# A change to a kernel

A Trainium2 kernel in raw Bass. Each change is traced through the code before it is run; then its result is given, and at the end why.

## The inputs

The reference program's inputs, by name, type and shape:

~~~text
x: float32 [16, 256, 256]
ctx_1024: float32 [16, 256, 256]
g_xattn: float32 [1]
g_ffn: float32 [1]
L0_xattn_Wq: float32 [256, 256]
L0_xattn_bq: float32 [256]
L0_xattn_Wk: float32 [256, 256]
L0_xattn_bk: float32 [256]
L0_xattn_Wv: float32 [256, 256]
L0_xattn_bv: float32 [256]
L0_xattn_Wo: float32 [256, 256]
L0_xattn_bo: float32 [256]
L0_ffn_W_r: float32 [256, 256]
L0_ffn_W_k: float32 [256, 256]
L0_ffn_W_v: float32 [256, 256]
L0_ffn_mu_r: float32 [256]
L0_ffn_mu_k: float32 [256]
~~~

## The kernel

This version passes the check below. Parts that the changes do not touch are left out, as marked.

~~~python
import concourse.bass as bass
from concourse import mybir
from contextlib import ExitStack
def flamingo_block(nc, x, ctx_t, g_xattn, g_ffn, w_q, b_q, w_k, b_k, w_v, b_v, w_o, b_o,
                   w_r, w_kf, w_vf, mu_r, mu_k, out):
    F32, F32R, BF16 = mybir.dt.float32, mybir.dt.float32r, mybir.dt.bfloat16
    ALU, ACT, AX = mybir.AluOpType, mybir.ActivationFunctionType, mybir.AxisListType
    SP, PE = mybir.EngineType.SP, mybir.EngineType.PE
    DVE, ACTE, POOL = mybir.EngineType.DVE, mybir.EngineType.Activation, mybir.EngineType.Pool
    B, T, D = x.shape
    H = 16
    DH = D // H
    HALF = 64
    P = 128
    C = T // P
    FC = D // P
    GH = 4
    G = H // GH
    BAND = P + HALF
    UNITS = G * C
    PAD = P // GH
    SHIFT = 4 * DH
    MASKED = -3.0e38
    EPS = 1e-5
    LOOP_FROM, LOOP_TO = 5, B - 1
    LAST = B + 3
    x_v = x.rearrange("b (c p) d -> b p c d", p=P)
    ctx_v = ctx_t.rearrange("b (f p) t -> b p f t", p=P)
    out_v = out.rearrange("b (c p) d -> b p c d", p=P)
    q_scratch = nc.dram_tensor("q_scratch", [2, 2, D, T], F32, kind="Internal").ap()
    k_scratch = nc.dram_tensor("k_scratch", [2, 2, D, T], F32, kind="Internal").ap()
    es = ExitStack()
    with es:
        def sb(name, shape, dt=F32):
            return es.enter_context(nc.sbuf_tensor(name, shape, dt))
        def pairs(name, shape, dt=F32):
            return [sb(f"{name}{i}", shape, dt) for i in range(2)]
        def sem(name):
            return es.enter_context(nc.semaphore(name))
        W = {"k": w_k, "v": w_v, "q": w_q, "o": w_o, "r": w_r, "kf": w_kf, "vf": w_vf}
        NAMES = list(W)
        w_hi = {n: sb(f"w_hi_{n}", [P, FC, D], F32R) for n in NAMES}
        w_lo = {n: sb(f"w_lo_{n}", [P, FC, D], F32R) for n in NAMES}
        cols = sb("cols", [P, 5, FC])
        bq_scaled = sb("bq_scaled", [P, FC])
        bo_row = sb("bo_row", [P, D])
        bo_gated = sb("bo_gated", [P, D])
        gates = sb("gates", [P, 2])
        gate = sb("gate", [P, 2])
        half_gate = sb("half_gate", [P, 1])
        ident = sb("ident", [P, P])
        ident_b = sb("ident_b", [P, P], BF16)
        mask_f = sb("mask_f", [P, C, 2, BAND])
        mask_b = sb("mask_b", [P, C, 2 * BAND], BF16)
        neg_half = sb("neg_half", [P, C])
        q_tail = sb("q_tail", [P - SHIFT, 1, T])
        k_tail = sb("k_tail", [P - SHIFT, 1, T])
        x_in = pairs("x_in", [P, C, D])
        ctx_in = pairs("ctx_in", [P, FC, T])
        stats1, mv1, rstd1 = sb("stats1", [P, C, 6]), sb("mv1", [P, C, 2]), sb("rstd1", [P, C])
        var1 = sb("var1", [P, C])
        xn = sb("xn", [P, C, D])
        xnt_hi, xnt_lo = sb("xnt_hi", [P, FC, T], F32R), sb("xnt_lo", [P, FC, T], F32R)
        ctx_hi, ctx_lo = sb("ctx_hi", [P, FC, T], F32R), sb("ctx_lo", [P, FC, T], F32R)
        q_parts = sb("q_parts", [P, 2, FC, T], F32R)
# ... lines 66 to 81 left out
        x2n = sb("x2n", [P, C, D])
        x2t = sb("x2t", [P, FC, T + 1])
        step = sb("step", [P, FC, T])
        mr, mk = sb("mr", [P, FC, T]), sb("mk", [P, FC, T])
        mr_hi, mr_lo = sb("mr_hi", [P, FC, T], F32R), sb("mr_lo", [P, FC, T], F32R)
        mk_hi, mk_lo = sb("mk_hi", [P, FC, T], F32R), sb("mk_lo", [P, FC, T], F32R)
        gate_r = sb("gate_r", [P, C, D])
        k_relu, k_sq = sb("k_relu", [P, FC, T]), sb("k_sq", [P, FC, T])
        ka_hi, ka_lo = sb("ka_hi", [P, FC, T], F32R), sb("ka_lo", [P, FC, T], F32R)
        y = sb("y", [P, C, D])
        result = sb("result", [P, C, D])
        w_raw = dict(zip(NAMES, (x_res, x_bias, x2[0], x2[1], mr, mk, k_sq)))
        ps_scores = es.enter_context(nc.psum_tensor("ps_scores", [P, 2, 512], F32))
        ps_probs = es.enter_context(nc.psum_tensor("ps_probs", [P, 2, 512], F32))
        ps_pv = es.enter_context(nc.psum_tensor("ps_pv", [P, 512], F32))
        bank_x = es.enter_context(nc.psum_tensor("bank_x", [P, 512], F32))
        bank_y = es.enter_context(nc.psum_tensor("bank_y", [P, 512], F32))
        bank_z = es.enter_context(nc.psum_tensor("bank_z", [P, 512], F32))
        weights_in, small_in = sem("weights_in"), sem("small_in")
        gates_done, ident_done, const_done = sem("gates_done"), sem("ident_done"), sem("const_done")
        w_scaled, w_hi_done, w_lo_done = sem("w_scaled"), sem("w_hi_done"), sem("w_lo_done")
        mask_done, bias_done, tails_set = sem("mask_done"), sem("bias_done"), sem("tails_set")
        dve_settled, pool_settled = sem("dve_settled"), sem("pool_settled")
        x_loaded, ctx_loaded, res_loaded = sem("x_loaded"), sem("ctx_loaded"), sem("res_loaded")
        q_spilled, k_spilled = sem("q_spilled"), sem("k_spilled")
        q_stacked, k_stacked, stored = sem("q_stacked"), sem("k_stacked"), sem("stored")
        max_placed = [sem(f"max_placed{g}") for g in range(G)]
        (stats1_done, mv1_done, var1_done, rstd1_done, xn_done, xnt_ready, xnt_hi_done,
         xnt_lo_done) = (sem(n) for n in ("stats1_done", "mv1_done", "var1_done", "rstd1_done",
                                          "xn_done", "xnt_ready", "xnt_hi_done", "xnt_lo_done"))
        ctx_hi_done, ctx_lo_done = sem("ctx_hi_done"), sem("ctx_lo_done")
        q_ready, q_hi_done, q_lo_done = sem("q_ready"), sem("q_hi_done"), sem("q_lo_done")
        k_ready, k_hi_done, k_lo_done = sem("k_ready"), sem("k_hi_done"), sem("k_lo_done")
        v_ready, v_done = sem("v_ready"), sem("v_done")
        scores_ready = [sem(f"scores_ready{u}") for u in range(UNITS)]
        max_done = [sem(f"max_done{u}") for u in range(UNITS)]
        maxt_ready = [sem(f"maxt_ready{g}") for g in range(G)]
# ... lines 119 to 140 left out
        def wait(eng, s, b, per_batch=1):
            if not isinstance(b, int):
                eng.wait_ge(s, b * per_batch + per_batch)
            elif b >= 0:
                eng.wait_ge(s, (min(b, B - 1) + 1) * per_batch)
        def settle(eng, s):
            eng.sem_inc(s, 1)
        def at(a, b):
            return a[b] if isinstance(b, int) else a[bass.ds(b, 1)].rearrange("o p c d -> (o p) c d")
        def run(eng, iteration):
            for i in range(LOOP_FROM):
                iteration(i, i % 2)
            with eng.Fori(LOOP_FROM, LOOP_TO - 1, 2) as i:
                iteration(i, LOOP_FROM % 2)
                iteration(i + 1, (LOOP_FROM + 1) % 2)
            for i in range(LOOP_TO, LAST):
                iteration(i, i % 2)
        def has(b):
            return not isinstance(b, int) or 0 <= b < B
        def probs_unit(i, slot):
            return (slot + UNITS // 2) % UNITS, (i - 1 if slot >= UNITS // 2 else i - 2)
        def pv_unit(i, slot):
            return probs_unit(i, slot - 1) if slot else probs_unit(i - 1, UNITS - 1)
        block = es.enter_context(nc.Block())
        @block.sync
        def _(sp):
            for n, col in enumerate((b_q, b_k, b_v, mu_r, mu_k)):
                sp.dma_start(cols[:, n, :], col).then_inc(small_in, 16)
            sp.dma_start(gates[:, 0:1], g_xattn.to_broadcast([P, 1])).then_inc(small_in, 16)
            sp.dma_start(gates[:, 1:2], g_ffn.to_broadcast([P, 1])).then_inc(small_in, 16)
            sp.dma_start(bo_row[:], b_o.to_broadcast([P, D])).then_inc(small_in, 16)
            def load_x(b, p):
                wait(sp, xn_done, b - 2)
                sp.dma_start(x_in[p][:], at(x_v, b)).then_inc(x_loaded, 16)
            def load_ctx(b, p):
                wait(sp, ctx_lo_done, b - 2)
                sp.dma_start(ctx_in[p][:], at(ctx_v, b)).then_inc(ctx_loaded, 16)
            load_x(0, 0)
            load_ctx(0, 0)
            for n in NAMES:
                sp.dma_start(w_raw[n][:], W[n].rearrange("(f p) d -> p f d", p=P)).then_inc(weights_in, 16)
            sp.wait_ge(const_done, 2)
            for stack, tail in ((q_stack, q_tail), (k_stack, k_tail)):
                for p in range(2):
                    sp.dma_start(stack[p][SHIFT:P, :, :].bitcast(F32),
                                 tail[:].to_broadcast([P - SHIFT, H, T])).then_inc(tails_set, 16)
            sp.wait_ge(tails_set, 64)
            def spill_k(b, p):
                wait(sp, k_lo_done, b)
                wait(sp, k_stacked, b - 2, 64)
                sp.dma_start(k_scratch[p].rearrange("s (f r) t -> r s f t", f=FC),
                             k_parts[:].bitcast(F32)).then_inc(k_spilled, 16)
            def stack_k(b, p):
                wait(sp, k_spilled, b, 16)
                wait(sp, shifted_ready[UNITS - 1], b - 2)
                for n, part in enumerate((0, 0, 1, 1)):
                    sp.dma_start(k_stack[p][DH * n:DH * n + DH, :, :].bitcast(F32),
                                 k_scratch[p, part].rearrange("(h d) t -> d h t", d=DH)
                                 ).then_inc(k_stacked, 16)
            def spill_q(b, p):
                wait(sp, q_lo_done, b)
                wait(sp, q_stacked, b - 2, 80)
                sp.dma_start(q_scratch[p].rearrange("s (f r) t -> r s f t", f=FC),
                             q_parts[:].bitcast(F32)).then_inc(q_spilled, 16)
            def stack_q(b, p):
                wait(sp, q_spilled, b, 16)
                wait(sp, shifted_ready[UNITS - 1], b - 2)
                for n, part in enumerate((0, 1, 0, 1)):
                    sp.dma_start(q_stack[p][DH * n:DH * n + DH, :, :].bitcast(F32),
                                 q_scratch[p, part].rearrange("(h d) t -> d h t", d=DH)
                                 ).then_inc(q_stacked, 16)
                sp.dma_start(q_stack[p][SHIFT:SHIFT + 2, :, :].bitcast(F32),
                             q_tail[0:2, :, :].to_broadcast([2, H, T])).then_inc(q_stacked, 16)
            def place_max(b, p, g):
                wait(sp, maxt_lo_done[g], b)
                for part in range(2):
                    sp.dma_start(q_stack[p][SHIFT + part:SHIFT + part + 1, GH * g:GH * g + GH, :]
                                 .rearrange("o h (c t) -> o (h c) t", c=C).bitcast(F32),
                                 neg_max[:, g, part, :].bitcast(F32)).then_inc(max_placed[g], 16)
            def load_res(b):
                wait(sp, bias_added, b - 1)
                sp.dma_start(x_res[:], at(x_v, b)).then_inc(res_loaded, 16)
            def store(b):
                wait(sp, result_done, b)
                sp.dma_start(at(out_v, b), result[:]).then_inc(stored, 16)
            def iteration(i, p):
                if isinstance(i, int) and i == 2:
                    sp.wait_ge(w_lo_done, len(NAMES))
                if has(i - 2):
                    place_max(i - 2, p, 3)
                if has(i + 1):
                    load_x(i + 1, 1 - p)
                if has(i - 2):
                    load_res(i - 2)
                if has(i - 1):
                    place_max(i - 1, 1 - p, 0)
                if has(i):
                    spill_k(i, p)
                if has(i - 1):
                    place_max(i - 1, 1 - p, 1)
                if has(i):
                    stack_k(i, p)
                    spill_q(i, p)
                    stack_q(i, p)
                if has(i + 1):
                    load_ctx(i + 1, 1 - p)
                if has(i - 1):
                    place_max(i - 1, 1 - p, 2)
                if has(i - 3):
                    store(i - 3)
            run(sp, iteration)
            sp.wait_ge(stored, 16 * B)
        @block.tensor
        def _(pe):
            def product(dst, lhs, rhs, n):
                terms = [(l, r, f) for l, r in ((0, 0), (1, 0), (0, 1)) for f in range(n)]
                for k, (l, r, f) in enumerate(terms):
                    last = nc.tensor.matmul(dst, lhs(l, f), rhs(r, f), start=(k == 0),
                                            stop=(k == len(terms) - 1))
                return last
            def natural(bank, acts, w):
                for c in range(C):
                    last = product(bank[:, c * D:(c + 1) * D],
                                   lambda l, f: acts[l][:, f, c * P:(c + 1) * P],
                                   lambda r, f: (w_hi, w_lo)[r][w][:, f, :], FC)
                return last
            def transposed(bank, acts, w):
                for o in range(FC):
                    last = product(bank[:, o * T:(o + 1) * T],
                                   lambda l, f: (w_hi, w_lo)[l][w][:, f, o * P:(o + 1) * P],
                                   lambda r, f: acts[r][:, f, :], FC)
                return last
            def transpose_tokens(bank, src):
                for f in range(FC):
                    for c in range(C):
                        last = nc.tensor.transpose(bank[:, f * T + c * P:f * T + (c + 1) * P],
                                                   src[:, c, f * P:(f + 1) * P], ident[:])
                return last
            def scores(b, p, u):
                g, c = divmod(u, C)
                if u == 0:
                    wait(pe, k_stacked, b, 64)
                    wait(pe, q_stacked, b, 80)
                    wait(pe, max_done[UNITS - 1], b - 1)
                else:
                    wait(pe, max_done[u - 1], b)
                for j in range(GH):
# ... lines 288 to 297 left out
            def shifted(b, p, u):
                g, c = divmod(u, C)
                wait(pe, max_placed[g], b, 32)
                if u == 0:
                    wait(pe, exp_done[UNITS - 1], b - 1)
                else:
                    wait(pe, exp_done[u - 1], b)
                for j in range(GH):
# ... lines 306 to 312 left out
            def max_transpose(b, p, g, bank):
                wait(pe, max_done[C * g + C - 1], b)
                nc.tensor.transpose(bank[0:GH * C, 0:P],
                                    row_max[p][:, g, :, :].rearrange("q h c -> q (h c)"),
                                    ident[:]).then_inc(maxt_ready[g], 1)
            def pv(b, p, u):
                g, c = divmod(u, C)
                wait(pe, band_done[u], b)
                if u == 0:
                    wait(pe, v_done, b)
                if c == 0:
                    if g:
                        wait(pe, pv_out[g - 1], b)
                    else:
                        wait(pe, pv_out[G - 1], b - 1)
                for j in range(GH):
                    last = nc.tensor.matmul(ps_pv[PAD * j:PAD * (j + 1), c * HALF:c * HALF + BAND],
                                            v_aug[p][:, c, GH * g + j, :], probs[u % 4][:, j, :],
                                            start=(c == 0), stop=(c == C - 1), skip_group_check=True,
                                            tile_position=(0, PAD * j))
                last.then_inc(pv_done[u], 1)
            def iteration(i, p):
                a, b1, b2, b3 = i, i - 1, i - 2, i - 3
                if isinstance(i, int) and i == 2:
                    pe.wait_ge(w_lo_done, len(NAMES))
                for slot in range(UNITS):
                    if has(b1):
                        scores(b1, 1 - p, slot)
                    u, bu = probs_unit(i, slot)
                    if has(bu):
                        shifted(bu, p if slot < UNITS // 2 else 1 - p, u)
                    if slot == 0 and has(b2):
                        wait(pe, att_lo_done, b2 - 1)
                        max_transpose(b2, p, 3, bank_y)
                    if slot == 0 and has(b1):
                        wait(pe, y_done, b3 - 1)
                        natural(bank_x, (ctx_hi, ctx_lo), "v").then_inc(v_ready, 1)
                    if slot == 1 and has(b3):
                        wait(pe, x2n_done, b3)
                        wait(pe, maxt_lo_done[3], b2)
                        transpose_tokens(bank_y, x2n).then_inc(x2t_ready, 1)
                    if slot == 2 and has(b1):
                        wait(pe, x2_done, b3)
                        max_transpose(b1, 1 - p, 0, bank_z)
                    if slot == 2 and has(a):
                        wait(pe, xn_done, a)
                        wait(pe, v_done, b1)
                        transpose_tokens(bank_x, xn).then_inc(xnt_ready, 1)
                    if slot == 3 and has(a):
                        wait(pe, ctx_lo_done, a)
                        wait(pe, xnt_lo_done, a)
                        transposed(bank_x, (ctx_hi, ctx_lo), "k").then_inc(k_ready, 1)
                    if slot == 4 and has(b1):
                        wait(pe, maxt_lo_done[0], b1)
                        max_transpose(b1, 1 - p, 1, bank_z)
                    if slot == 4 and has(b3):
                        wait(pe, mr_lo_done, b3)
                        wait(pe, x2t_done, b3)
                        natural(bank_y, (mr_hi, mr_lo), "r").then_inc(r_ready, 1)
                    if slot == 4 and has(a):
                        wait(pe, k_lo_done, a)
                        transposed(bank_x, (xnt_hi, xnt_lo), "q").then_inc(q_ready, 1)
                    if slot == 5 and has(b3):
                        wait(pe, mk_lo_done, b3)
                        wait(pe, q_lo_done, a)
                        transposed(bank_x, (mk_hi, mk_lo), "kf").then_inc(kf_ready, 1)
                    if slot == 5 and has(b2):
                        wait(pe, pv_out[G - 1], b2)
                        wait(pe, r_done, b3)
                        wait(pe, maxt_lo_done[1], b1)
                        for c, bank in enumerate((bank_y, bank_z)):
                            for g in range(G):
                                last = nc.tensor.transpose(bank[:, g * P:(g + 1) * P],
                                                           heads_t[:, g, c * P:(c + 1) * P], ident[:])
                            last.then_inc(heads_ready[c], 1)
                    if slot == 6 and has(b1):
                        wait(pe, k_relu_done, b3)
                        max_transpose(b1, 1 - p, 2, bank_x)
                    if slot == 6 and has(b2):
                        wait(pe, heads_done[1], b2)
                        transpose_tokens(bank_y, heads).then_inc(att_ready, 1)
                    if slot == 7 and has(b2):
                        wait(pe, att_lo_done, b2)
                        natural(bank_z, (att_hi, att_lo), "o").then_inc(o_ready, 1)
                    if slot == 7 and has(b3):
                        wait(pe, ka_lo_done, b3)
                        wait(pe, maxt_lo_done[2], b1)
                        natural(bank_x, (ka_hi, ka_lo), "vf").then_inc(vf_ready, 1)
                    u, bu = pv_unit(i, slot)
                    if has(bu):
                        pv(bu, p if slot <= UNITS // 2 else 1 - p, u)
            pe.wait_ge(ident_done, 3)
            pe.wait_ge(mask_done, 3)
            pe.wait_ge(tails_set, 64)
            pe.wait_ge(w_lo_done, 3)
            run(pe, iteration)
        @block.scalar
        def _(act):
            act.wait_ge(small_in, 16 * 8)
            nc.scalar.activation(gate[:], gates[:], ACT.Tanh).then_inc(gates_done, 1)
            def split_ctx(b, p):
                wait(act, ctx_loaded, b, 16)
                wait(act, v_ready, b - 1)
                nc.scalar.activation(ctx_hi[:], ctx_in[p][:], ACT.Copy).then_inc(ctx_hi_done, 1)
            def hi(src, dst, bias, ready, used, done, b):
                wait(act, ready, b)
                wait(act, used[0], b - 1, used[1])
                for f in range(FC):
                    last = nc.scalar.activation(dst[:, f, :], src[:, f * T:(f + 1) * T],
                                                ACT.Identity, bias=bias[:, f:f + 1])
                last.then_inc(done, 1)
            def exponent(b, u):
                wait(act, shifted_ready[u], b)
                if u >= 4:
                    wait(act, pv_done[u - 4], b)
                else:
                    wait(act, pv_done[u + 4], b - 1)
                nc.scalar.activation(probs[u % 4][:].rearrange("p (a e) q -> p a (e q)", a=2),
                                     ps_probs[:, :, 0:2 * BAND], ACT.Exp).then_inc(exp_done[u], 1)
            def max_hi(b, g, bank):
                wait(act, maxt_ready[g], b)
                wait(act, max_placed[g], b - 1, 32)
                nc.scalar.activation(neg_max[:, g, 0, :], bank[0:GH * C, 0:P], ACT.Copy,
                                     scale=-1.0).then_inc(maxt_hi_done[g], 1)
            def iteration(i, p):
                a, b1, b2, b3 = i, i - 1, i - 2, i - 3
                if isinstance(i, int) and i == 2:
                    act.wait_ge(w_lo_done, len(NAMES))
                for slot in range(UNITS):
                    u, bu = probs_unit(i, slot)
# ... lines 443 to 446 left out
                    if slot == 0 and has(b1):
                        wait(act, v_ready, b1)
                        wait(act, pv_done[UNITS - 1], b1 - 2)
                        nc.scalar.activation(v_aug[1 - p][:, :, :, 0:DH],
                                             bank_x[:].rearrange("p (c h d) -> p c h d", c=C, h=H),
                                             ACT.Copy).then_inc(v_done, 1)
                    if slot == 1 and has(a):
                        split_ctx(a, p)
                    if slot == 1 and has(b3):
                        wait(act, x2t_ready, b3)
                        wait(act, mk_done, b3 - 1)
                        nc.scalar.activation(x2t[:, :, 1:T + 1],
                                             bank_y[:].rearrange("p (f t) -> p f t", f=FC),
                                             ACT.Copy).then_inc(x2t_done, 1)
                    if slot == 2 and has(b1):
                        max_hi(b1, 0, bank_z)
                    if slot == 2 and has(a):
                        wait(act, xnt_ready, a)
                        wait(act, q_ready, a - 1)
                        nc.scalar.activation(xnt_hi[:].rearrange("p f t -> p (f t)"), bank_x[:],
                                             ACT.Copy).then_inc(xnt_hi_done, 1)
                    if slot == 3 and has(a):
                        hi(bank_x, k_parts[:, 0], cols[:, 1, :], k_ready, (k_spilled, 16),
                           k_hi_done, a)
                    if slot == 4 and has(b1):
                        max_hi(b1, 1, bank_z)
                    if slot == 4 and has(b3):
                        wait(act, r_ready, b3)
                        wait(act, y_done, b3 - 1)
                        nc.scalar.activation(gate_r[:].rearrange("p c d -> p (c d)"), bank_y[:],
                                             ACT.Tanh, scale=0.5).then_inc(r_done, 1)
                    if slot == 4 and has(a):
                        hi(bank_x, q_parts[:, 0], bq_scaled, q_ready, (q_spilled, 16), q_hi_done, a)
                    if slot == 5 and has(b3):
                        wait(act, kf_ready, b3)
                        wait(act, k_sq_done, b3 - 1)
                        nc.scalar.activation(k_relu[:].rearrange("p f t -> p (f t)"), bank_x[:],
                                             ACT.Relu).then_inc(k_relu_done, 1)
                    if slot == 6 and has(b1):
                        max_hi(b1, 2, bank_x)
                    if slot == 6 and has(b2):
                        hi(bank_y, att_hi, cols[:, 2, :], att_ready, (o_ready, 1), att_hi_done, b2)
                    u, bu = pv_unit(i, slot)
                    if has(bu) and u % C == C - 1:
                        g = u // C
                        wait(act, pv_done[u], bu)
                        if g == 0:
                            wait(act, heads_ready[1], bu - 1)
                        nc.scalar.activation(heads_t[:, g, :], ps_pv[:, 0:T],
                                             ACT.Copy).then_inc(pv_out[g], 1)
            act.wait_ge(const_done, 2)
            act.wait_ge(bias_done, 2)
            run(act, iteration)
        @block.vector
        def _(dve):
            dve.wait_ge(small_in, 16 * 8)
            nc.vector.tensor_scalar(bq_scaled[:], cols[:, 0, :], DH ** -0.5, None,
                                    ALU.mult).then_inc(bias_done, 1)
            dve.wait_ge(gates_done, 1)
            nc.vector.tensor_scalar(bo_gated[:], bo_row[:], gate[:, 0:1], None,
                                    ALU.mult).then_inc(bias_done, 1)
            nc.vector.tensor_scalar(half_gate[:], gate[:, 1:2], 0.5, None,
                                    ALU.mult).then_inc(bias_done, 1)
            dve.wait_ge(weights_in, 16 * len(NAMES))
            dve.wait_ge(bias_done, 3)
            nc.vector.tensor_scalar(w_raw["q"][:], w_raw["q"][:], DH ** -0.5, None, ALU.mult)
            nc.vector.tensor_scalar(w_raw["o"][:], w_raw["o"][:], gate[:, 0:1], None, ALU.mult)
            nc.vector.tensor_scalar(w_raw["vf"][:], w_raw["vf"][:], half_gate[:], None,
                                    ALU.mult).then_inc(w_scaled, 1)
            dve.wait_ge(w_scaled, 1)
            for n in NAMES:
                nc.vector.tensor_copy(w_hi[n][:], w_raw[n][:]).then_inc(w_hi_done, 1)
            for n, name in enumerate(NAMES):
                dve.wait_ge(w_hi_done, n + 1)
                nc.vector.tensor_tensor(w_lo[name][:], w_raw[name][:], w_hi[name][:],
                                        ALU.subtract).then_inc(w_lo_done, 1)
            def statistics(src, stats, mv, stats_sem, mv_sem, b):
                for c in range(C):
                    last = nc.vector.bn_stats(stats[:, c, :], src[:, c, :])
                last.then_inc(stats_sem, 1)
                wait(dve, stats_sem, b)
                settle(dve, dve_settled)
                for c in range(C):
                    last = nc.vector.bn_aggr(mv[:, c, :], stats[:, c:c + 1, :])
                last.then_inc(mv_sem, 1)
            def normalise(dst, src, mv, rstd):
                for c in range(C):
                    last = nc.vector.tensor_scalar(dst[:, c, :], src[:, c, :], mv[:, c, 0:1],
                                                   rstd[:, c:c + 1], ALU.subtract, ALU.mult)
                return last
            def lo(src, hi_part, dst, bias, done, b):
                for f in range(FC):
                    last = nc.vector.scalar_tensor_tensor(
                        out=dst[:, f, :], in0=src[:, f * T:(f + 1) * T], scalar=bias[:, f:f + 1],
                        in1=hi_part[:, f, :], op0=ALU.add, op1=ALU.subtract)
                last.then_inc(done, 1)
            def maxima(b, p, u):
                g, c = divmod(u, C)
                wait(dve, scores_ready[u], b)
                if u % C == 0:
                    wait(dve, maxt_ready[g], b - 2)
                nc.vector.tensor_reduce(
                    row_max[p][:, g, :, c].rearrange("q (a e) -> q a e", a=2),
                    ps_scores[:, :, 0:2 * BAND].rearrange("q a (e k) -> q a e k", e=2),
                    AX.X, ALU.max).then_inc(max_done[u], 1)
            def max_lo(b, g, bank):
                wait(dve, maxt_hi_done[g], b)
                nc.vector.scalar_tensor_tensor(
                    out=neg_max[:, g, 1, :], in0=bank[0:GH * C, 0:P], scalar=-1.0,
                    in1=neg_max[:, g, 0, :], op0=ALU.mult, op1=ALU.subtract
                ).then_inc(maxt_lo_done[g], 1)
            def iteration(i, p):
                a, b1, b2, b3 = i, i - 1, i - 2, i - 3
                if isinstance(i, int) and i == 2:
                    dve.wait_ge(w_lo_done, len(NAMES))
                for slot in range(UNITS):
                    if has(b1):
                        maxima(b1, 1 - p, slot)
                    if slot == 0 and has(b3):
                        wait(dve, rstd2_done, b3)
                        wait(dve, x2t_ready, b3 - 1)
                        normalise(x2n, x2[1 - p], mv2, rstd2).then_inc(x2n_done, 1)
                    if slot == 0 and has(b2):
                        max_lo(b2, 3, bank_y)
                    if slot == 0 and has(a):
                        wait(dve, x_loaded, a, 16)
                        wait(dve, xn_done, a - 1)
                        wait(dve, var1_done, a - 1)
                        statistics(x_in[p], stats1, mv1, stats1_done, mv1_done, a)
                    if slot == 1 and has(a):
                        wait(dve, rstd1_done, a)
                        wait(dve, xnt_ready, a - 1)
                        normalise(xn, x_in[p], mv1, rstd1).then_inc(xn_done, 1)
                    if slot == 2 and has(b3):
                        wait(dve, step_done, b3)
                        for dst, m, done, lo_done in ((mr, 3, mr_done, mr_lo_done),
                                                      (mk, 4, mk_done, mk_lo_done)):
                            wait(dve, lo_done, b3 - 1)
                            for f in range(FC):
                                last = nc.vector.scalar_tensor_tensor(
                                    out=dst[:, f, :], in0=step[:, f, :], scalar=cols[:, m, f:f + 1],
                                    in1=x2t[:, f, 0:T], op0=ALU.mult, op1=ALU.add)
                            last.then_inc(done, 1)
                        wait(dve, mr_done, b3)
                        wait(dve, r_ready, b3 - 1)
                        nc.vector.tensor_copy(mr_hi[:], mr[:]).then_inc(mr_hi_done, 1)
                    if slot == 2 and has(b1):
                        max_lo(b1, 0, bank_z)
                    if slot == 2 and has(a):
                        wait(dve, xnt_hi_done, a)
                        nc.vector.tensor_tensor(xnt_lo[:].rearrange("p f t -> p (f t)"), bank_x[:],
                                                xnt_hi[:].rearrange("p f t -> p (f t)"),
                                                ALU.subtract).then_inc(xnt_lo_done, 1)
                    if slot == 3 and has(b3):
                        wait(dve, mk_done, b3)
                        wait(dve, kf_ready, b3 - 1)
                        nc.vector.tensor_copy(mk_hi[:], mk[:]).then_inc(mk_hi_done, 1)
                        wait(dve, mr_hi_done, b3)
                        nc.vector.tensor_tensor(mr_lo[:], mr[:], mr_hi[:],
                                                ALU.subtract).then_inc(mr_lo_done, 1)
                    if slot == 3 and has(a):
                        wait(dve, k_hi_done, a)
                        lo(bank_x, k_parts[:, 0], k_parts[:, 1], cols[:, 1, :], k_lo_done, a)
                    if slot == 4 and has(b1):
                        max_lo(b1, 1, bank_z)
                    if slot == 4 and has(a):
                        wait(dve, q_hi_done, a)
                        lo(bank_x, q_parts[:, 0], q_parts[:, 1], bq_scaled, q_lo_done, a)
                    if slot == 5 and has(b2):
                        for c, bank in enumerate((bank_y, bank_z)):
                            v = bank[:].rearrange("q (h r) -> q h r", h=H)
                            wait(dve, heads_ready[c], b2)
                            wait(dve, heads_done[c], b2 - 1)
                            wait(dve, att_ready, b2 - 1)
                            nc.vector.reciprocal(inv_sum[:, c, :], v[:, :, DH]).then_inc(inv_done[c], 1)
                            wait(dve, inv_done[c], b2)
                            nc.vector.tensor_tensor(
                                heads[:, c, :].rearrange("q (h d) -> q h d", h=H), v[:, :, 0:DH],
                                inv_sum[:, c, :].unsqueeze(2).to_broadcast([P, H, DH]),
                                ALU.mult).then_inc(heads_done[c], 1)
                    if slot == 6 and has(b1):
                        max_lo(b1, 2, bank_x)
                    if slot == 6 and has(b2):
                        wait(dve, att_hi_done, b2)
                        lo(bank_y, att_hi, att_lo, cols[:, 2, :], att_lo_done, b2)
                    if slot == 6 and has(b3):
                        wait(dve, k_sq_done, b3)
                        wait(dve, vf_ready, b3 - 1)
                        nc.vector.tensor_copy(ka_hi[:], k_sq[:]).then_inc(ka_hi_done, 1)
                        wait(dve, ka_hi_done, b3)
                        nc.vector.tensor_tensor(ka_lo[:], k_sq[:], ka_hi[:],
                                                ALU.subtract).then_inc(ka_lo_done, 1)
                    if slot == 7 and has(b2):
                        wait(dve, o_ready, b2)
                        wait(dve, bias_added, b2)
                        wait(dve, result_done, b2 - 2)
                        nc.vector.tensor_tensor(x2[p][:].rearrange("p c d -> p (c d)"), bank_z[:],
                                                x_bias[:].rearrange("p c d -> p (c d)"),
                                                ALU.add).then_inc(x2_done, 1)
# ... lines 646 to 649 left out
                    if slot == 7 and has(b3):
                        wait(dve, vf_ready, b3)
                        wait(dve, r_done, b3)
                        wait(dve, result_done, b3 - 1)
                        nc.vector.scalar_tensor_tensor(
                            out=y[:].rearrange("p c d -> p (c d)"),
                            in0=gate_r[:].rearrange("p c d -> p (c d)"), scalar=1.0, in1=bank_x[:],
                            op0=ALU.add, op1=ALU.mult).then_inc(y_done, 1)
            run(dve, iteration)
        @block.gpsimd
        def _(pool):
# ... lines 661 to 666 left out
            def band(t, c, heads_, fill):
                first = HALF if c == 0 else P
                nc.gpsimd.affine_select(out=t[:, :, 0:first], in_=t[:, :, 0:first],
                                        compare_op=ALU.is_ge, fill=fill,
                                        base=HALF if c == 0 else 0, pattern=[[0, heads_], [1, first]],
                                        channel_multiplier=-1)
                return nc.gpsimd.affine_select(out=t[:, :, first:BAND], in_=t[:, :, first:BAND],
                                               compare_op=ALU.is_ge, fill=fill, base=0,
                                               pattern=[[0, heads_], [-1, BAND - first]],
                                               channel_multiplier=1)
# ... lines 677 to 692 left out
            def rstd(var, mv, dst, mv_sem, var_sem, rstd_sem, used, b):
                wait(pool, mv_sem, b)
                wait(pool, used, b - 1)
                settle(pool, pool_settled)
                nc.gpsimd.tensor_scalar(var[:], mv[:, :, 1], EPS, None, ALU.add).then_inc(var_sem, 1)
                wait(pool, var_sem, b)
                nc.gpsimd.tensor_tensor(dst[:], var[:], neg_half[:], ALU.pow).then_inc(rstd_sem, 1)
            def iteration(i, p):
                a, b1, b2, b3 = i, i - 1, i - 2, i - 3
                if isinstance(i, int) and i == 2:
                    pool.wait_ge(w_lo_done, len(NAMES))
                for slot in range(UNITS):
                    if slot == 6 and has(b3):
                        wait(pool, k_relu_done, b3)
                        wait(pool, ka_lo_done, b3 - 1)
                        nc.gpsimd.tensor_tensor(k_sq[:], k_relu[:], k_relu[:],
                                                ALU.mult).then_inc(k_sq_done, 1)
                    u, bu = probs_unit(i, slot)
                    if has(bu):
# ... lines 712 to 716 left out
                    if slot == 1 and has(b3):
                        wait(pool, x2t_done, b3)
                        wait(pool, mk_done, b3 - 1)
                        nc.gpsimd.tensor_tensor(step[:], x2t[:, :, 1:T + 1], x2t[:, :, 0:T],
                                                ALU.subtract).then_inc(step_done, 1)
                    if slot == 1 and has(a):
                        wait(pool, ctx_hi_done, a)
                        wait(pool, v_ready, a - 1)
                        nc.gpsimd.tensor_tensor(ctx_lo[:], ctx_in[p][:], ctx_hi[:],
                                                ALU.subtract).then_inc(ctx_lo_done, 1)
                    if slot == 3 and has(b2):
                        wait(pool, res_loaded, b2, 16)
# ... lines 729 to 732 left out
                    if slot == 4 and has(b3):
                        wait(pool, mk_hi_done, b3)
                        wait(pool, kf_ready, b3 - 1)
                        nc.gpsimd.tensor_tensor(mk_lo[:], mk[:], mk_hi[:],
                                                ALU.subtract).then_inc(mk_lo_done, 1)
                    if slot == 7 and has(b2):
                        rstd(var2, mv2, rstd2, mv2_done, var2_done, rstd2_done, x2n_done, b2)
# ... lines 740 to 745 left out
_INS = ['x', 'ctx_t', 'g_xattn', 'g_ffn', 'w_q', 'b_q', 'w_k', 'b_k', 'w_v', 'b_v', 'w_o', 'b_o',
        'w_r', 'w_kf', 'w_vf', 'mu_r', 'mu_k']
def kernel(x, ctx_1024, g_xattn, g_ffn, L0_xattn_Wq, L0_xattn_bq, L0_xattn_Wk, L0_xattn_bk,
# ... lines 749 to 754 left out
    def columns(v):
        return np.asarray(v).reshape(2, 128).T
    def transposed(w):
        return np.swapaxes(np.asarray(w), -1, -2)
# ... lines 759 to 770 left out
    for name in _INS:
        a = np.ascontiguousarray(laid_out[name])
        arrays[f"in_{name}"] = a
        args.append(nc.dram_tensor(f"in_{name}", a.shape, mybir.dt.from_np(a.dtype),
                                   kind="ExternalInput").ap())
    args.append(nc.dram_tensor("out_x", (16, 256, 256), mybir.dt.float32, kind="ExternalOutput").ap())
# ... lines 777 to 780 left out
~~~

## The check

Each version is built for the chip and then run in the instruction-level simulator with its race detector on. The run must end, and the outputs must be finite and agree with the reference within bounds. A version can fail by a data race, a semaphore race, a deadlock, NaN or inf, wrong values, a read of memory that it has not written, or a refusal by the build. The simulator fills memory that was never written with NaN and refuses most reads of bytes that still belong to an earlier tile. The race detector takes semaphore waits and drains, with what follows from them, as order. Queue order serves between TensorE's matmuls and transposes, except in the row-tile case below; on another engine it does not order a compute instruction's write after an earlier compute instruction's read, whatever the distance. It also counts as data races, when nothing orders them, two engines on one PSUM bank and 32-partition quadrant, reads included; two matmuls from different row tiles of one tiling mode into one bank and quadrant; and two Pool instructions in which different Q7 cores both read or both write the same 16 partitions, the cores being counted from each operand's start partition. A wait on an engine's compute instruction covers its earlier compute instructions. Most reads of SBUF or PSUM bytes last written under another tensor's name are refused, padding included.

## Change 1, to the kernel above

~~~diff
--- before.py
+++ after.py
@@ -39,6 +39,7 @@
             return es.enter_context(nc.semaphore(name))
         W = {"k": w_k, "v": w_v, "q": w_q, "o": w_o, "r": w_r, "kf": w_kf, "vf": w_vf}
         NAMES = list(W)
+        FIRST = NAMES[:3]
         w_hi = {n: sb(f"w_hi_{n}", [P, FC, D], F32R) for n in NAMES}
         w_lo = {n: sb(f"w_lo_{n}", [P, FC, D], F32R) for n in NAMES}
         cols = sb("cols", [P, 5, FC])
@@ -97,7 +98,7 @@
         bank_x = es.enter_context(nc.psum_tensor("bank_x", [P, 512], F32))
         bank_y = es.enter_context(nc.psum_tensor("bank_y", [P, 512], F32))
         bank_z = es.enter_context(nc.psum_tensor("bank_z", [P, 512], F32))
-        weights_in, small_in = sem("weights_in"), sem("small_in")
+        first_in, weights_in, small_in = sem("first_in"), sem("weights_in"), sem("small_in")
         gates_done, ident_done, const_done = sem("gates_done"), sem("ident_done"), sem("const_done")
         w_scaled, w_hi_done, w_lo_done = sem("w_scaled"), sem("w_hi_done"), sem("w_lo_done")
         mask_done, bias_done, tails_set = sem("mask_done"), sem("bias_done"), sem("tails_set")
@@ -171,20 +172,24 @@
             sp.dma_start(bo_row[:], b_o.to_broadcast([P, D])).then_inc(small_in, 16)
             def load_x(b, p):
                 wait(sp, xn_done, b - 2)
+                if isinstance(b, int) and b == 1:
+                    sp.wait_ge(stats1_done, 1)
                 sp.dma_start(x_in[p][:], at(x_v, b)).then_inc(x_loaded, 16)
             def load_ctx(b, p):
                 wait(sp, ctx_lo_done, b - 2)
+                if isinstance(b, int) and b == 1:
+                    sp.wait_ge(ctx_hi_done, 1)
                 sp.dma_start(ctx_in[p][:], at(ctx_v, b)).then_inc(ctx_loaded, 16)
             load_x(0, 0)
             load_ctx(0, 0)
             for n in NAMES:
-                sp.dma_start(w_raw[n][:], W[n].rearrange("(f p) d -> p f d", p=P)).then_inc(weights_in, 16)
+                sp.dma_start(w_raw[n][:], W[n].rearrange("(f p) d -> p f d", p=P)
+                             ).then_inc(first_in if n in FIRST else weights_in, 16)
             sp.wait_ge(const_done, 2)
             for stack, tail in ((q_stack, q_tail), (k_stack, k_tail)):
                 for p in range(2):
                     sp.dma_start(stack[p][SHIFT:P, :, :].bitcast(F32),
                                  tail[:].to_broadcast([P - SHIFT, H, T])).then_inc(tails_set, 16)
-            sp.wait_ge(tails_set, 64)
             def spill_k(b, p):
                 wait(sp, k_lo_done, b)
                 wait(sp, k_stacked, b - 2, 64)
@@ -238,6 +243,8 @@
                     spill_k(i, p)
                 if has(i - 1):
                     place_max(i - 1, 1 - p, 1)
+                if isinstance(i, int) and i == 0:
+                    sp.wait_ge(tails_set, 64)
                 if has(i):
                     stack_k(i, p)
                     spill_q(i, p)
@@ -403,7 +410,6 @@
                         pv(bu, p if slot <= UNITS // 2 else 1 - p, u)
             pe.wait_ge(ident_done, 3)
             pe.wait_ge(mask_done, 3)
-            pe.wait_ge(tails_set, 64)
             pe.wait_ge(w_lo_done, 3)
             run(pe, iteration)
         @block.scalar
@@ -495,31 +501,39 @@
                         nc.scalar.activation(heads_t[:, g, :], ps_pv[:, 0:T],
                                              ACT.Copy).then_inc(pv_out[g], 1)
             act.wait_ge(const_done, 2)
-            act.wait_ge(bias_done, 2)
+            act.wait_ge(bias_done, 1)
             run(act, iteration)
         @block.vector
         def _(dve):
             dve.wait_ge(small_in, 16 * 8)
             nc.vector.tensor_scalar(bq_scaled[:], cols[:, 0, :], DH ** -0.5, None,
                                     ALU.mult).then_inc(bias_done, 1)
-            dve.wait_ge(gates_done, 1)
-            nc.vector.tensor_scalar(bo_gated[:], bo_row[:], gate[:, 0:1], None,
-                                    ALU.mult).then_inc(bias_done, 1)
-            nc.vector.tensor_scalar(half_gate[:], gate[:, 1:2], 0.5, None,
-                                    ALU.mult).then_inc(bias_done, 1)
-            dve.wait_ge(weights_in, 16 * len(NAMES))
-            dve.wait_ge(bias_done, 3)
-            nc.vector.tensor_scalar(w_raw["q"][:], w_raw["q"][:], DH ** -0.5, None, ALU.mult)
-            nc.vector.tensor_scalar(w_raw["o"][:], w_raw["o"][:], gate[:, 0:1], None, ALU.mult)
-            nc.vector.tensor_scalar(w_raw["vf"][:], w_raw["vf"][:], half_gate[:], None,
-                                    ALU.mult).then_inc(w_scaled, 1)
-            dve.wait_ge(w_scaled, 1)
-            for n in NAMES:
-                nc.vector.tensor_copy(w_hi[n][:], w_raw[n][:]).then_inc(w_hi_done, 1)
-            for n, name in enumerate(NAMES):
-                dve.wait_ge(w_hi_done, n + 1)
-                nc.vector.tensor_tensor(w_lo[name][:], w_raw[name][:], w_hi[name][:],
-                                        ALU.subtract).then_inc(w_lo_done, 1)
+            def split_weights(names, first):
+                for n, name in enumerate(names):
+                    nc.vector.tensor_copy(w_hi[name][:], w_raw[name][:]).then_inc(w_hi_done, 1)
+                for n, name in enumerate(names):
+                    dve.wait_ge(w_hi_done, first + n + 1)
+                    nc.vector.tensor_tensor(w_lo[name][:], w_raw[name][:], w_hi[name][:],
+                                            ALU.subtract).then_inc(w_lo_done, 1)
+            def first_weights():
+                dve.wait_ge(first_in, 16 * len(FIRST))
+                nc.vector.tensor_scalar(w_raw["q"][:], w_raw["q"][:], DH ** -0.5, None,
+                                        ALU.mult).then_inc(w_scaled, 1)
+                dve.wait_ge(w_scaled, 1)
+                split_weights(FIRST, 0)
+            def other_weights():
+                dve.wait_ge(gates_done, 1)
+                nc.vector.tensor_scalar(bo_gated[:], bo_row[:], gate[:, 0:1], None,
+                                        ALU.mult).then_inc(bias_done, 1)
+                nc.vector.tensor_scalar(half_gate[:], gate[:, 1:2], 0.5, None,
+                                        ALU.mult).then_inc(bias_done, 1)
+                dve.wait_ge(weights_in, 16 * (len(NAMES) - len(FIRST)))
+                dve.wait_ge(bias_done, 3)
+                nc.vector.tensor_scalar(w_raw["o"][:], w_raw["o"][:], gate[:, 0:1], None, ALU.mult)
+                nc.vector.tensor_scalar(w_raw["vf"][:], w_raw["vf"][:], half_gate[:], None,
+                                        ALU.mult).then_inc(w_scaled, 1)
+                dve.wait_ge(w_scaled, 2)
+                split_weights(NAMES[len(FIRST):], len(FIRST))
             def statistics(src, stats, mv, stats_sem, mv_sem, b):
                 for c in range(C):
                     last = nc.vector.bn_stats(stats[:, c, :], src[:, c, :])
@@ -577,6 +591,17 @@
                         wait(dve, rstd1_done, a)
                         wait(dve, xnt_ready, a - 1)
                         normalise(xn, x_in[p], mv1, rstd1).then_inc(xn_done, 1)
+                    if isinstance(i, int) and (i, slot) == (0, 1):
+                        first_weights()
+                    if isinstance(i, int) and (i, slot) == (0, 7):
+                        other_weights()
+                    if slot == 2 and has(b1):
+                        max_lo(b1, 0, bank_z)
+                    if slot == 2 and has(a):
+                        wait(dve, xnt_hi_done, a)
+                        nc.vector.tensor_tensor(xnt_lo[:].rearrange("p f t -> p (f t)"), bank_x[:],
+                                                xnt_hi[:].rearrange("p f t -> p (f t)"),
+                                                ALU.subtract).then_inc(xnt_lo_done, 1)
                     if slot == 2 and has(b3):
                         wait(dve, step_done, b3)
                         for dst, m, done, lo_done in ((mr, 3, mr_done, mr_lo_done),
@@ -590,13 +615,6 @@
                         wait(dve, mr_done, b3)
                         wait(dve, r_ready, b3 - 1)
                         nc.vector.tensor_copy(mr_hi[:], mr[:]).then_inc(mr_hi_done, 1)
-                    if slot == 2 and has(b1):
-                        max_lo(b1, 0, bank_z)
-                    if slot == 2 and has(a):
-                        wait(dve, xnt_hi_done, a)
-                        nc.vector.tensor_tensor(xnt_lo[:].rearrange("p f t -> p (f t)"), bank_x[:],
-                                                xnt_hi[:].rearrange("p f t -> p (f t)"),
-                                                ALU.subtract).then_inc(xnt_lo_done, 1)
                     if slot == 3 and has(b3):
                         wait(dve, mk_done, b3)
                         wait(dve, kf_ready, b3 - 1)
~~~

### Trace

**Step 1. The hunks.**
- H1: `FIRST = NAMES[:3]`, which is k, v, q.
- H2: new semaphore `first_in`.
- H3: `load_x(1)` gains a wait on `stats1_done` ≥ 1 and `load_ctx(1)` on `ctx_hi_done` ≥ 1. The weight DMAs are split over `first_in` (k, v, q) and `weights_in` (o, r, kf, vf). `sp.wait_ge(tails_set, 64)` leaves the prologue.
- H4: that wait reappears at i = 0, before `stack_k`.
- H5: `pe.wait_ge(tails_set, 64)` is removed. `pe.wait_ge(w_lo_done, 3)` stays in the prologue.
- H6: ACT waits on `bias_done` ≥ 1 instead of 2. The DVE weight preparation becomes `first_weights` and `other_weights`, touching `w_raw`, `w_hi`, `w_lo`, `w_scaled`, `w_hi_done`, `w_lo_done`, `bo_gated` and `half_gate`.
- H7: `first_weights()` is called at (i, slot) = (0, 1), `other_weights()` at (0, 7). The slot-2 `max_lo` (`bank_z`) and `xnt_lo` (`bank_x`) move ahead of the `mr`/`mk` block.
- H8: the old copies of those two blocks are removed.

**Step 2. Constants.** B = 16, T = D = 256, C = FC = 2, G = 4, UNITS = 8. The loop runs i = 0 to 4 unrolled, then `Fori(5, 14, 2)` covering 5 to 14, then 15 to 18. Every `isinstance(i, int)` test of the change concerns i = 0 or b = 1, which lie in the unrolled part.

**Step 3. Does the PE prologue wait for `w_lo_done` ≥ 3 on a DVE step that needs PE?** DVE at i = 0 has a = 0 and no b1, b2 or b3.
- Slot 0 waits on `x_loaded` ≥ 16, then runs `statistics`, which raises `stats1_done` and `mv1_done`.
- Slot 1 waits on `rstd1_done` ≥ 1. `wait(dve, xnt_ready, -1)` emits nothing. `normalise` runs, then `first_weights()`.
- `first_weights` waits on `first_in` ≥ 48. SP issues those three DMAs before any wait of its own, and `w_lo_done` reaches 3.

No PE semaphore appears on this path. `rstd1_done` comes from Pool's `rstd`. The call for batch a and the Pool prologue are left out. The printed helper waits on `mv_sem`, on `used` at b − 1 = −1 (nothing) and on its own `var_sem`, so the printed lines form no cycle.

**Step 4. Does ACT or SP block the first iteration?** `bias_done` reaches 2 only at (0, 7), after `q_lo` of batch 0, which needs ACT's `hi`. A wait for 2 would have closed a cycle. The new value 1 is met by `bq_scaled` in the DVE prologue, which is the operand ACT reads in `hi(bank_x, q_parts[:, 0], bq_scaled, ...)`. The later increments come from the same engine in order.

SP at i = 0 runs `load_x(1)` first, waiting on `stats1_done` ≥ 1, which needs only the `small_in` loads and the load of x[0]. `load_ctx(1)` waits on `ctx_hi_done` ≥ 1, which ACT raises at (0, 1) after `ctx_loaded` ≥ 16. Both waits are met without anything later on SP.

**Step 5. Can two DMAs meet the same wait on `x_loaded` or `ctx_loaded`?** The Trainium skill, "DMA: Bandwidth & Descriptors", states that two DMAs in flight on one semaphore can fill each other's count.
- Without a new wait, load 1 could overlap load 0. `stats1_done` ≥ 1 follows `wait(dve, x_loaded, 0, 16)`, so load 1 is issued only after that wait has passed.
- Load b ≥ 2 waits on `xn_done` of b − 2 and, earlier on SP, on `q_lo_done` of b − 1 through `spill_q` at i − 1. That DVE increment follows DVE's `x_loaded` wait for b − 1.
- `load_ctx(i + 1)` follows `spill_k(i)`, whose chain runs `k_lo_done` → `k_hi_done` → `k_ready` → `ctx_lo_done` → `ctx_hi_done` → the `ctx_loaded` wait.

`first_in` is awaited only at its total of 48, and `weights_in` only at 16 × 4 = 64. Each wait has one way to be met.

**Step 6. Are the tails ordered without PE's wait?** The tail DMAs write rows 64 to 127 of both `q_stack` and `k_stack` parities. SP waits for the full 64 before `stack_k(0)`. `stack_q` overwrites rows `SHIFT:SHIFT + 2` after that wait, so the write follows the tail write.

PE first reads the stacks in `scores(0, ·, 0)` at i = 1, behind `k_stacked` ≥ 64 and `q_stacked` ≥ 80. Those DMAs were issued after SP's `tails_set` wait, so the order follows for both parities. The matmul lines of `scores` and `shifted` are left out, and their printed waits precede them.

**Step 7. Do the counts of `w_hi_done`, `w_lo_done` and `w_scaled` hold?**
- `first_weights`: `w_scaled` goes to 1 and is awaited at 1. Copies raise `w_hi_done` to 1, 2, 3, with waits at 1, 2, 3. `w_lo_done` reaches 3.
- `other_weights`: `bias_done` goes to 2 and 3 and is awaited at 3 before `half_gate` is read. `w_scaled` goes to 2 on the vf scale, which covers the earlier o scale. Copies raise `w_hi_done` to 4 through 7, with waits `3 + n + 1` = 4 through 7. `w_lo_done` ends at 7 = `len(NAMES)`.

PE uses k at (0, 3), q at (0, 4) and v at (1, 0), all under the wait for 3. It uses o at (2, 7), and r, kf, vf from i = 3, all after `pe.wait_ge(w_lo_done, 7)` at i = 2. The operands and engine are those of the old instructions.

**Step 8. Are the `w_raw` buffers overwritten before the later split reads them?** k → `x_res`, v → `x_bias`, q → `x2[0]`, o → `x2[1]`, r → `mr`, kf → `mk`, vf → `k_sq`.
- `load_res(0)` writes `x_res` at i = 2.
- `x_bias` is written in Pool's slot-3 block under `has(b2)`, whose body is left out. `bo_gated`, which ACT's printed lines never read, is written before `w_lo_done` reaches 7.
- `x2[p]` is first written at (2, 7). `mr`, `mk` and `k_sq` are first written at i = 3.

SP, ACT, DVE and Pool each wait on `w_lo_done` ≥ 7 at the top of i = 2. That count is reached at (0, 7), which depends only on i = 0 work, `gates_done` and `weights_in`.

**Step 9. Does the slot-2 reorder create a cycle or a bank conflict?**
- `max_lo(b1, 0)` needs `maxt_hi_done[0]`, from PE's slot-2 `max_transpose`. That waits on `x2_done` of b3 (previous iteration) and `max_done[1]` (DVE slot 1).
- `xnt_lo` needs `xnt_hi_done`, from PE's transpose after `xn_done` (slot 1) and `v_done`.
- Earlier PE work in slots 0 to 2 needs `max_done[0]`, `max_done[1]`, `x2n_done` and `maxt_lo_done[3]`, all raised in DVE slots 0 and 1.
- ACT's earlier slot-1 copy needs `mk_done` of b3 − 1, from the previous iteration.

None of these needs `mr_done` or `mk_done` of b3. Each moved read keeps its wait on ACT's read of the same bank, and PE's next writes wait on `xnt_lo_done` (slot 3) and `maxt_lo_done[0]` (slot 4). `xnt_lo`'s overwrite is ordered after PE's q matmul of a − 1 through `wait(act, q_ready, a - 1)`. At i = 5, inside `Fori`, `xnt_hi_done` is awaited at 6, and at i = 15 at 16. At i = 16 only `max_lo` remains. `mr` and `mk` keep their `step_done` and `lo_done` waits, and the moved blocks share no tensor with them.

**Step 10. Weighing.** No printed line yields a race, a cycle or a miscount, and one added semaphore is the only growth. The riskiest new access is PE's read of the tail rows of the stacks without its own wait. It is closed by `sp.wait_ge(tails_set, 64)` ahead of `stack_k`, carried through `k_stacked` and `q_stacked`. The early `load_x(1)` is closed by `stats1_done`. The remaining doubt lies in Pool's prologue and `rstd` placement, which are left out. The forecast is a pass.

Verdict before the run: it passes the check (chance of passing: 80 in 100).

### Result

The version passed the check.

## Why change 1 passed

A near version failed with a semaphore race:

~~~text
SemaphoreRace: SP (I-74) increments semaphore 114:x_loaded from 16 to 32 and is not ordered after DVE (I-3395)'s wait for it >= 16, which can be met by SP (I-60) (incremented it to 16) and also by this update: on hardware the wait may pass after either.
~~~

From that version to this one:

~~~diff
--- before.py
+++ after.py
@@ -173,7 +173,11 @@
             def load_x(b, p):
                 wait(sp, xn_done, b - 2)
+                if isinstance(b, int) and b == 1:
+                    sp.wait_ge(stats1_done, 1)
                 sp.dma_start(x_in[p][:], at(x_v, b)).then_inc(x_loaded, 16)
             def load_ctx(b, p):
                 wait(sp, ctx_lo_done, b - 2)
+                if isinstance(b, int) and b == 1:
+                    sp.wait_ge(ctx_hi_done, 1)
                 sp.dma_start(ctx_in[p][:], at(ctx_v, b)).then_inc(ctx_loaded, 16)
             load_x(0, 0)
~~~

The weak place is the second load on `x_loaded`. The deciding rule is in the message and in the Trainium skill, "DMA: Bandwidth & Descriptors": two DMAs in flight on one semaphore can fill each other's count.

In the near version `load_x(1)` has no wait on its data, because `wait(sp, xn_done, b - 2)` emits nothing at b = 1. Its increment from 16 to 32 (I-74, likely `load_x(1)`) could meet DVE's wait for 16 (I-3395) in place of I-60, likely `load_x(0)`. The line `sp.wait_ge(stats1_done, 1)` closes this: `bn_stats` raises that semaphore only after `wait(dve, x_loaded, a, 16)` has passed.

The kernel before the change also lacked this wait. One thing that likely protected it (not run separately):
- SP waited on `tails_set` ≥ 64 before `load_x(1)`.

It counts DMAs issued after `load_x(0)`, and the same page states that an SDMA engine's semaphore increment lands only after that SDMA engine's earlier writes. The change moves this wait later.

The `ctx_hi_done` wait looks redundant (not run): `load_ctx(1)` already follows `spill_k(0)`, whose `k_lo_done` wait leads back to ACT's `ctx_loaded` wait.

On a chip. No chip run of this version is shown, and a pass in the simulator leaves that open.

The trace in hindsight. Step 5 decided it, closing `load_x(1)` with `stats1_done`, though it missed the moved `tails_set` wait as a likely cause.

Step 5 is false for later loads: "`q_lo_done` of b − 1 through `spill_q` at i − 1". Load b is issued at i = b − 1, so that spill is batch b − 2 and does not follow DVE's wait for b − 1. The likely protection is SP's `k_spilled` and `q_spilled` waits on DMAs issued after load b − 1.

Step 10 ranked the tail read riskiest; the near run failed at `x_loaded`. Steps 3, 6 and 8 rested on left-out lines. The pass settles those doubts for the simulator only.

To carry over. When a prologue wait is moved later or removed in a raw Bass kernel, check the first two DMAs that share a completion semaphore. The b − 2 guard emits nothing for b = 0 and 1, so give the second load a wait before it that follows the first load's completion or its consumer's wait, or a semaphore of its own.
